# A change to a kernel

A Trainium2 kernel in raw Bass. Each change is traced through the code before it is run; then its result is given, and at the end why.

## The inputs

From the reference program:

~~~python
kernel_name = 'mk_decoder_preln_d2_seqx_r4_6996e3'
~~~

The reference program's inputs, by name, type and shape:

~~~text
x: float32 [32, 128, 256]
ctx_1024: float32 [32, 128, 256]
fside_BxS2_0: float32 [32, 128]
L0_attn_Wq: float32 [256, 256]
L0_attn_bq: float32 [256]
L0_attn_Wk: float32 [256, 256]
L0_attn_bk: float32 [256]
L0_attn_Wv: float32 [256, 256]
L0_attn_bv: float32 [256]
L0_attn_Wo: float32 [256, 256]
L0_attn_bo: float32 [256]
L0_attn_scale: float32 [1]
L0_xattn_Wq_w: float32 [256, 256]
L0_xattn_Wq_b: float32 [256]
L0_xattn_Wk_w: float32 [256, 256]
L0_xattn_Wk_b: float32 [256]
L0_xattn_Wv_w: float32 [256, 256]
L0_xattn_Wv_b: float32 [256]
L0_ffn_router_w: float32 [256, 8]
L0_ffn_router_b: float32 [8]
L0_ffn_expert_w: float32 [8, 256, 256]
L0_ffn_expert_b: float32 [8, 256]
L1_attn_W_qkv: float32 [256, 768]
L1_attn_W_out: float32 [256, 256]
L1_xattn_Wq: float32 [256, 256]
L1_xattn_Wkv: float32 [256, 512]
L1_xattn_Wo: float32 [256, 256]
L1_xattn_q_norm_w: float32 [16]
L1_xattn_k_norm_w: float32 [16]
L1_ffn_clip_x: float32 [1]
L1_ffn_clip_down: float32 [1]
L1_ffn_w_gate: float32 [704, 256]
L1_ffn_w_up: float32 [704, 256]
L1_ffn_w_down: float32 [256, 704]
~~~

## The kernel

This version passes the check below. Parts that the changes do not touch are left out, as marked.

~~~python
import numpy as np
import concourse.bass as bass
from concourse import mybir
from contextlib import ExitStack
F32 = mybir.dt.float32
BF16 = mybir.dt.bfloat16
F32R = mybir.dt.float32r
U32 = mybir.dt.uint32
ALU = mybir.AluOpType
ACT = mybir.ActivationFunctionType
AX = mybir.AxisListType
B, S, D = 32, 128, 256
P = 128
KC = D // P
H, HD = 16, 16
HG = 4
E = 8
I = 704
IC = -(-I // P)
EPS = 1e-5
RMS_EPS = float(np.finfo(np.float32).eps)
QMAX = 127.0
# ... lines 23 to 28 stand in the diff
    if isinstance(value, int) and value <= 0:
        return
    eng.wait_ge(sem, value)
def pipeline(eng, body, depth, turn=2, count=B):
    last = count + depth - 1
# ... lines 34 to 50 left out
def seq(x, b):
    if isinstance(b, int):
        return x[:, b, :]
    return x[:, bass.ds(b, 1), :].rearrange("p a d -> p (a d)")
# ... lines 55 to 58 left out
class Norm:
    def __init__(self, ctx, nc, name, sem):
# ... lines 61 to 64 left out
        self.mean_done = sem("mean_done")
        self.eps_added = sem("eps_added")
        self.rstd_done = sem("rstd_done")
def norm_statistics(dve, n, k, x, b, par):
    waits(dve, n.rstd_done, b - 1)
    dve.bn_stats(n.stats[:, par, :], seq(x, b))
    dve.drain()
    dve.bn_aggr(n.mean_var[:, par, :], n.stats[:, par, :]).then_inc(n.mean_done, 1)
def norm_rstd(pool, n, k, b, par):
    pool.wait_ge(n.mean_done, b + 1)
    pool.tensor_tensor(n.var_eps[:, par, :], n.mean_var[:, par, 1:2], k.eps[:, 0:1], ALU.add).then_inc(n.eps_added, 1)
# ... lines 76 to 82 stand in the diff
    with ExitStack() as ctx:
        sems = []
        def sb(n, shape, dt=F32):
            return ctx.enter_context(nc.sbuf_tensor(f"{name}_{n}", shape, dt))
        def bank(n):
            return ctx.enter_context(nc.psum_tensor(f"{name}_{n}", [P, 512], F32))
        def sem(n):
            sems.append(ctx.enter_context(nc.semaphore(f"{name}_{n}")))
            return sems[-1]
        split = isinstance(w_in, tuple)
        rotated = rope is not None or batch_rope is not None
        late = batch_rope is not None
# ... lines 95 to 97 left out
        norm = Norm(ctx, nc, name, sem)
        xn = sb("xn", [P, 2, D])
        xn_t = sb("xn_t", [P, 2, KC, S], F32R if x_split else F32)
        if x_split:
            xn_low = sb("xn_low", [P, 2, KC, S], F32R)
            xn_low_done = sem("xn_low_done")
        if ctx_t is not None:
            c_t = sb("c_t", [P, 2, KC, S])
            c_loaded = [sem(f"c_loaded{i}") for i in range(2)]
            if split:
                c_high = sb("c_high", [P, 2, KC, S], F32R)
                c_low = sb("c_low", [P, 2, KC, S], F32R)
                c_high_done, c_low_done = sem("c_high_done"), sem("c_low_done")
        if rotated:
            qk = sb("qk", [P, 2 * D])
            by_cos = sb("by_cos", [P, 2 * D])
            by_sin = sb("by_sin", [P, 2 * D])
            qk_rot = sb("qk_rot", [P, 2 * D])
        if late:
# ... lines 117 to 130 stand in the diff
        o_n = sb("o_n", [P, D])
        o_t = sb("o_t", [P, KC, S])
        if by_position:
# ... lines 134 to 136 left out
        score_banks = [bank(f"scores{i}") for i in range(HG)]
        vm_bank, qk_bank, turn_bank, o_bank = map(bank, ("vm_bank", "qk_bank", "turn_bank", "o_bank"))
        v_p, neg_max_p = vm_bank[:, 0:D], vm_bank[:, D:D + S]
# ... lines 140 to 142 left out
        (v_ready, xn_done, xn_tp_done, xn_t_done, qk_p_done, v_p_done, v_done, qk_done, cos_done,
         sin_done, rot_done, qkt_p_done, qk_t_done, scores_done, max_done, high_done, parts_done,
         max_p_done, max_t_done, shifted, exp_done, zeroed, pv_done, o_wide_done, o_rows_done,
         share_done, o_n_done, o_tp_done, o_t_done, out_p_done, x_biased, x_done) = map(sem, (
# ... lines 147 to 155 left out
        if ctx_t is not None:
            @block.sync
            def _(sp):
                def load(b, par):
                    waits(sp, c_low_done if split else v_p_done, b - 1)
# ... lines 161 to 170 left out
        def _(pe):
            for s, n in loads:
                pe.wait_ge(s, n)
            def turn_x(b, par):
                pe.wait_ge(xn_done, b + 1)
                if late:
                    waits(pe, v_done, b - 1)
                    waits(pe, max_t_done, b - 3)
# ... lines 179 to 187 left out
            def project_qk(b, par):
                pe.wait_ge(xn_t_done, b + 1)
                waits(pe, qk_t_done if not rotated else squared if late else qk_done, b)
# ... lines 191 to 198 left out
                elif split:
# ... lines 200 to 203 left out
                    pe.wait_ge(c_high_done, b + 1)
                    for n, (left, right) in enumerate(((c_high, w_high), (c_high, w_low),
                                                       (c_low, w_high))):
                        if n == 2:
                            pe.wait_ge(c_low_done, b + 1)
# ... lines 209 to 219 left out
            def project_v(b, par):
                waits(pe, v_done, b)
                waits(pe, max_t_done, b - 1)
# ... lines 223 to 234 left out
                last.then_inc(v_p_done, 1)
            def turn_qk(b):
                pe.wait_ge(rot_done, b + 1)
# ... lines 238 to 247 left out
            def scores(b, par):
                waits(pe, exp_done, 4 * b)
                pe.wait_ge(qk_t_done, b + 1)
                for j in range(4):
                    for g in range(HG):
                        c, _, half = head_rows(group_heads(g)[j])
                        strip = slice(32 * g, 32 * g + 32)
                        last = pe.matmul(score_banks[g][:, j * S:(j + 1) * S],
                                         q_t[strip, par, c, :], k_t[strip, par, half, c, :],
                                         start=j == 0, stop=True, skip_group_check=True)
                        if (mask is None or mask_by_dve) and j == 3:
# ... lines 259 to 267 stand in the diff
                    for g in range(HG):
                        c, _, half = head_rows(group_heads(g)[j])
                        strip = slice(32 * g, 32 * g + 32)
                        pe.matmul(score_banks[g][:, j * S:(j + 1) * S],
                                  k_t[strip, par, half, c, :], q_t[strip, par, c, :],
                                  start=j == 0, stop=True, skip_group_check=True)
            def turn_max(b):
                pe.wait_ge(parts_done, b + 1)
                pe.wait_ge(v_done, upto(b + 2))
                if late:
                    pe.wait_ge(xn_t_done, upto(b + 4))
                pe.transpose(neg_max_p, neg_max_parts[:].rearrange("p g r -> p (g r)").bitcast(F32),
# ... lines 280 to 292 stand in the diff
                pe.wait_ge(v_done, b + 1)
                waits(pe, x_done, b)
                for h in range(H):
                    g, j, strip = h % 8 // 2, 2 * (h // 8) + h % 2, 32 * (h % 4)
                    last = pe.matmul(o_bank[strip:strip + 32, h // 4 * S:(h // 4 + 1) * S],
                                     v[:, vbuf, h, :], probs_t[:, g, j, :], start=True, stop=True,
                                     skip_group_check=True)
                    if h >= H - 4:
# ... lines 301 to 344 left out
        def _(dve):
            def head_max(b, g):
                dve.wait_ge(scores_done, 4 * b + g + 1)
# ... lines 348 to 354 left out
                else:
                    dve.tensor_reduce(neg_max[:, g, :],
                                      score_banks[g][:].rearrange("p (j s) -> p j s", j=4),
                                      axis=AX.X, op=ALU.max, negate=True).then_inc(max_done, 1)
# ... lines 359 to 371 left out
            def by_cosines(b, tab):
                dve.wait_ge(qk_done, b + 1)
                waits(dve, rot_done, b)
                cos = tab[:, 0:2 * HD].rearrange("p (a d) -> p a d", a=2)
                dve.tensor_tensor(by_cos[:].rearrange("p (a h d) -> p a h d", a=2, h=H),
                                  qk[:].rearrange("p (a h d) -> p a h d", a=2, h=H),
                                  cos[:, :, None, :].broadcast_to([P, 2, H, HD]),
                                  ALU.mult).then_inc(cos_done, 1)
            def body(t, phase, live):
                par, xp = phase % 2, (phase - XN) % 2
# ... lines 382 to 401 left out
                if live(QK) and late:
                    b = t - QK
                    dve.wait_ge(rms_done, b + 1)
                    dve.wait_ge(turned, b + 1)
                    waits(dve, qkt_p_done, b)
                    dve.tensor_tensor(qk_rot[:].rearrange("p (h d) -> p h d", d=HD),
                                      by_cos[:].rearrange("p (h d) -> p h d", d=HD),
                                      rms[:, :, None].broadcast_to([P, 2 * H, HD]),
                                      ALU.mult).then_inc(rot_done, 1)
# ... lines 411 to 413 left out
                if live(PR) and rotated and not late:
                    b = t - PR
                    dve.wait_ge(qk_p_done, b + 1)
# ... lines 417 to 423 stand in the diff
                    dve.reciprocal(share[:], o_rows[:, :, HD]).then_inc(share_done, 1)
                    dve.wait_ge(share_done, b + 1)
                    waits(dve, o_tp_done, b)
# ... lines 427 to 436 stand in the diff
                if live(XN) and x_split:
                    b = t - XN
                    dve.wait_ge(xn_t_done, b + 1)
                    waits(dve, v_p_done, b - 1)
# ... lines 441 to 454 stand in the diff
                    waits(dve, out_p_done, b)
                    dve.tensor_copy(o_t[:].rearrange("p c t -> p (c t)"), o_tp).then_inc(o_t_done, 1)
                if live(PR) and rotated:
                    b = t - PR
                    dve.wait_ge(sin_done, b + 1)
                    dve.wait_ge(cos_done, b + 1)
                    if not late:
                        waits(dve, qkt_p_done, b)
                        dve.tensor_tensor(qk_rot[:], by_cos[:], by_sin[:], ALU.add).then_inc(rot_done, 1)
                    else:
                        dve.tensor_tensor(by_cos[:], by_cos[:], by_sin[:], ALU.add).then_inc(turned, 1)
                if live(PR) and qkv_bias is not None:
                    b = t - PR
                    dve.wait_ge(v_p_done, b + 1)
# ... lines 469 to 471 left out
                    dve.tensor_tensor(v[:, (phase - PR) % 4, :, 0:HD],
                                      v_p.rearrange("p (h d) -> p h d", d=HD),
                                      qkv_bias[:, 2 * D:3 * D].rearrange("p (h d) -> p h d", d=HD),
                                      ALU.add).then_inc(v_done, 1)
# ... lines 476 to 478 left out
                if live(PV):
# ... lines 480 to 483 left out
                    dve.tensor_tensor(seq(x, b), out_p, seq(x, b), ALU.add).then_inc(x_done, 1)
# ... lines 485 to 489 left out
        def _(act):
# ... lines 491 to 495 left out
            def copy_qk_t(b, par):
                src = turn_bank if rotated else qk_bank
                act.wait_ge(qkt_p_done if rotated else qk_p_done, b + 1)
# ... lines 499 to 505 left out
            def body(t, phase, live):
                xp = (phase - XN) % 2
                if live(QK) and not late:
                    copy_qk_t(t - QK, (phase - QK) % 2)
                if live(XN) and ctx_t is not None and split:
                    b = t - XN
                    act.wait_ge(c_loaded[xp], 8 * (b - xp) + 16)
                    waits(act, v_p_done, b - 1)
                    act.activation(c_high[:, xp, :, :].rearrange("p c t -> p (c t)"),
                                   c_t[:, xp, :, :].rearrange("p c t -> p (c t)"), ACT.Copy
                                   ).then_inc(c_high_done, 1)
                if live(PV):
# ... lines 518 to 520 left out
                    act.activation(o_wide[:], o_bank[:], ACT.Copy).then_inc(o_wide_done, 1)
                if live(XN):
                    b = t - XN
                    act.wait_ge(xn_tp_done, b + 1)
                    waits(act, v_p_done, b - 1)
                    act.activation(xn_t[:, xp, :, :].rearrange("p c t -> p (c t)"), xn_tp,
                                   ACT.Copy).then_inc(xn_t_done, 1)
                if live(PR) and late:
                    b = t - PR
# ... lines 530 to 532 left out
                    act.activation(qk[:], qk_bank[:], ACT.Copy).then_inc(qk_done, 1)
                    waits(act, summed, b)
                    act.activation(squares[:], qk_bank[:], ACT.Square).then_inc(squared, 1)
                if live(SC):
# ... lines 537 to 543 stand in the diff
                    exps(t - SC, 0)
                if live(PV) and not turn_by_dve:
                    b = t - PV
                    act.wait_ge(o_tp_done, b + 1)
                    waits(act, out_p_done, b)
                    act.activation(o_t[:].rearrange("p c t -> p (c t)"), o_tp,
                                   ACT.Copy).then_inc(o_t_done, 1)
# ... lines 551 to 553 left out
                if live(PR) and qkv_bias is None:
                    b = t - PR
                    if isinstance(t, int) and t == PR:
                        act.wait_ge(v_ready, 2)
                    act.wait_ge(v_p_done, b + 1)
                    waits(act, pv_done, 4 * b - 12)
                    act.activation(v[:, (phase - PR) % 4, :, 0:HD],
                                   v_p.rearrange("p (h d) -> p h d", d=HD), ACT.Copy).then_inc(v_done, 1)
# ... lines 562 to 570 stand in the diff
                    pool.tensor_tensor(seq(x, b), seq(x, b), out_bias[:], ALU.add
                                       ).then_inc(x_biased, 1)
                if live(PR) and rotated:
                    b = t - PR
                    pool.wait_ge(qk_done, b + 1)
                    waits(pool, turned if late else rot_done, b)
                    tab = rope if not late else seq(batch_rope, b)
                    sin = tab[:, 2 * HD:4 * HD].rearrange("p (a f d) -> p a f d", a=2, f=2)
                    dst = by_sin[:].rearrange("p (a h f d) -> p a h f d", a=2, h=H, f=2)
                    src = qk[:].rearrange("p (a h f d) -> p a h f d", a=2, h=H, f=2)
                    for f in range(2):
                        last = pool.tensor_tensor(dst[:, :, :, f, :], src[:, :, :, 1 - f, :],
                                                  sin[:, :, f, :][:, :, None, :].broadcast_to(
                                                      [P, 2, H, HD // 2]), ALU.mult)
                    last.then_inc(sin_done, 1)
                if live(SC) and by_position:
                    b = t - SC
                    for g in range(HG):
                        pool.wait_ge(exp_done, 4 * b + g + 1)
                        pool.tensor_tensor(arrived[:, g:g + 1], k.eps[:, 0:1], k.eps[:, 0:1], ALU.add)
                        pool.affine_select(probs_t[:, g, :, :], probs_t[:, g, :, :], [[0, 4], [1, S]],
                                           ALU.is_ge, 0.0, base=0, channel_multiplier=-1
# ... lines 593 to 605 stand in the diff
        blocks.close()
        clear(nc, sems)
def context_attention(nc, name, x, k, w_in, q_bias, k_bias, v_bias, ctx_t, loads,
                      pool_after=None):
    with ExitStack() as ctx:
        sems = []
        def sb(n, shape, dt=F32):
            return ctx.enter_context(nc.sbuf_tensor(f"{name}_{n}", shape, dt))
        def bank(n):
            return ctx.enter_context(nc.psum_tensor(f"{name}_{n}", [P, 512], F32))
        def sem(n):
            sems.append(ctx.enter_context(nc.semaphore(f"{name}_{n}")))
            return sems[-1]
        norm = Norm(ctx, nc, name, sem)
        xn = sb("xn", [P, 2, D])
        xn_t = sb("xn_t", [P, 2, KC, S])
        c_t = sb("c_t", [P, 2, KC, S])
# ... lines 623 to 633 left out
        c_loaded = [sem(f"c_loaded{i}") for i in range(2)]
        (xn_done, xn_tp_done, xn_t_done, q_p_done, k_p_done, v_p_done, v_done, q_t_done, k_t_done,
         scores_done, max_done, exp_done, share_done, pt_p_done, pt_done, out_p_done, x_done) = map(
             sem, ("xn_done", "xn_tp_done", "xn_t_done", "q_p_done", "k_p_done", "v_p_done", "v_done",
# ... lines 638 to 655 left out
        def _(pe):
            for s, n in loads:
                pe.wait_ge(s, n)
            def body(t, phase, live):
# ... lines 660 to 668 left out
                if live(3):
# ... lines 670 to 672 left out
                    pe.transpose(pt_bank[:, 0:S], probs[:, other, :], k.ident[:]).then_inc(pt_p_done, 1)
                if live(2):
# ... lines 675 to 681 left out
                    last.then_inc(scores_done, 1)
                if live(1):
# ... lines 684 to 689 left out
                    last.then_inc(v_p_done, 1)
# ... lines 691 to 714 left out
        def _(dve):
            def body(t, phase, live):
# ... lines 717 to 722 left out
                if live(2):
                    b = t - 2
                    dve.wait_ge(scores_done, b + 1)
# ... lines 726 to 730 left out
                if live(1):
                    b = t - 1
                    dve.wait_ge(v_p_done, b + 1)
                    waits(dve, out_p_done, b - 3)
                    dve.tensor_tensor(v[:, (phase - 1) % 4, :], v_bank[:, 0:D], v_bias[:],
                                      ALU.add).then_inc(v_done, 1)
# ... lines 737 to 742 left out
                if live(1):
                    dve.wait_ge(q_p_done, b + 1)
                    waits(dve, scores_done, b - 1)
# ... lines 746 to 749 left out
                if live(2):
                    b = t - 2
                    dve.wait_ge(exp_done, b + 1)
                    dve.reciprocal(share[:, (phase - 2) % 4, :], total[:, par, :]).then_inc(share_done, 1)
                if live(3):
# ... lines 755 to 757 left out
                    dve.scalar_tensor_tensor(seq(x, b), out_bank[:, 0:D], share[:, (phase - 3) % 4, :],
                                             seq(x, b), ALU.mult, ALU.add).then_inc(x_done, 1)
            pipeline(dve, body, 4, 4)
        @block.scalar
        def _(act):
            def body(t, phase, live):
                par, other = phase % 2, 1 - phase % 2
                if live(1):
# ... lines 766 to 768 left out
                    act.activation(xn_t[:, other, :, :].rearrange("p c t -> p (c t)"),
                                   xn_tp, ACT.Copy).then_inc(xn_t_done, 1)
# ... lines 771 to 778 left out
                if live(1):
                    b = t - 1
                    act.wait_ge(k_p_done, b + 1)
                    waits(act, scores_done, b - 1)
# ... lines 783 to 797 left out
def experts(nc, name, x, k, w_router, router_bias, w_experts, expert_bias, loads,
            pool_after=None):
    with ExitStack() as ctx:
        sems = []
        def sb(n, shape, dt=F32):
            return ctx.enter_context(nc.sbuf_tensor(f"{name}_{n}", shape, dt))
        def bank(n):
            return ctx.enter_context(nc.psum_tensor(f"{name}_{n}", [P, 512], F32))
        def sem(n):
            sems.append(ctx.enter_context(nc.semaphore(f"{name}_{n}")))
            return sems[-1]
        norm = Norm(ctx, nc, name, sem)
# ... lines 810 to 826 left out
        (xn_done, xn_tp_done, xn_t_done, logits_p_done, logits_done, top_done, best_done, max_done,
         exp_done, best_f_done, gate_done, weight_done, weight_tp_done, weight_t_done, pair_done,
         bias_done, added, xn_high_done, xn_low_done) = map(sem, (
# ... lines 830 to 992 left out
UT = U * S
# ... lines 994 to 997 left out
def quantised_ffn(nc, name, x, k, w_gate, w_up, w_down, clips, out, loads):
    with ExitStack() as ctx:
        def sb(n, shape, dt=F32, c=ctx):
            return c.enter_context(nc.sbuf_tensor(f"{name}_{n}", shape, dt))
        def bank(n, c, dt=F32):
            return c.enter_context(nc.psum_tensor(f"{name}_{n}", [P, 2048 // (4 if dt == F32 else 2)], dt))
        def sem(n):
# ... lines 1005 to 1036 left out
        with ExitStack() as part:
# ... lines 1038 to 1043 left out
            scale = dict(gate=gate_scale, up=up_scale, down=down_scale)
# ... lines 1045 to 1092 left out
            def _(act):
                act.activation(exps[:], clips[:], ACT.Exp, scale=-1.0).then_inc(sig_exp, 1)
                for number, n in enumerate(names):
                    act.wait_ge(inverted, number + 1)
                    for c in range(shapes[n][1]):
                        last = act.activation(raw[n][:, c, :], raw[n][:, c, :], ACT.Copy, bias=ROUND,
                                              scale=inverse[n][:, c:c + 1])
# ... lines 1100 to 1123 left out
            def _(dve):
# ... lines 1125 to 1156 left out
                for c in range(KC):
                    dve.tensor_scalar(diagonal[:, c, :], k.ident[:], down_scale[:, c:c + 1], None,
                                      ALU.mult).then_inc(diag_done, 1)
# ... lines 1160 to 1180 left out
        with ExitStack() as part:
# ... lines 1182 to 1188 left out
            (zeroed, scaled, clipped, x_ints_done, x_turned2, x_ints_t_done, gate_done, up_done,
             silu_done, hidden_done, hidden_maxed, h_maxed, h_turned, h_taken, h_spread, sc) = map(
                 sem, ("zeroed", "scaled", "clipped", "x_ints_done", "x_turned2", "x_ints_t_done",
# ... lines 1192 to 1195 left out
            def _(pe):
                def body(t, par, live):
# ... lines 1198 to 1208 left out
                    if live(3):
                        u = t - 3
                        pe.wait_ge(x_ints_t_done, u + 1)
                        for i in range(IC):
                            n = IC * u + i
                            for w_t, banks, freed, done in (
# ... lines 1215 to 1222 left out
                                last.then_inc(done, 1)
# ... lines 1224 to 1226 left out
            def _(act):
                def body(t, par, live):
# ... lines 1229 to 1240 left out
                    if live(2):
# ... lines 1242 to 1244 left out
                        act.activation(x_ints_t[:, par, :, :].rearrange("p c t -> p (c t)"),
                                       turn_bank[:], ACT.Copy).then_inc(x_ints_t_done, 1)
                    if live(3):
                        silus(2, 4)
                    if live(0):
                        act.activation(unit(xn_all, t), unit(xn_all, t), ACT.Copy, bias=ROUND,
                                       scale=act_inverse[:, 0:1]).then_inc(scaled, 1)
# ... lines 1252 to 1265 left out
            def _(dve):
                dve.memset(hidden_max[:], 0.0).then_inc(zeroed, 1)
                dve.wait_ge(zeroed, 1)
                def body(t, par, live):
# ... lines 1270 to 1274 left out
                    if live(3):
                        u = t - 3
                        for i in range(IC):
# ... lines 1278 to 1288 left out
                            dve.scalar_tensor_tensor(dst, up_banks[i % 3][0:r, :],
                                                     up_scale[0:r, i:i + 1], silu[0:r, i % 3, :],
                                                     ALU.mult, ALU.mult).then_inc(hidden_done, 1)
# ... lines 1292 to 1302 left out
                dve.tensor_scalar(act_scale[:, 1:2], max_bank[:, P:P + 1], sig[:, 1:2], 1.0 / QMAX,
                                  ALU.mult, ALU.mult).then_inc(sc, 1)
# ... lines 1305 to 1309 left out
        with ExitStack() as part:
# ... lines 1311 to 1313 left out
            h_scaled, h_clipped, h_ints_done, down_done, addend_done, x_done = map(sem, (
                "h_scaled", "h_clipped", "h_ints_done", "down_done", "addend_done", "x_done"))
            stored = [sem(f"stored{i}") for i in range(UNITS)]
# ... lines 1317 to 1324 left out
            def _(dve):
                def body(t, par, live):
                    if live(0):
                        for r, lo, hi in parts:
                            h = hidden_part(t, r, lo, hi)
                            dve.tensor_scalar(h, h, act_inverse[0:r, 1:2], ROUND,
                                              ALU.mult, ALU.add).then_inc(h_scaled, 1)
# ... lines 1332 to 1337 left out
                    if live(1):
                        u = t - 1
                        for s in range(U):
# ... lines 1341 to 1343 left out
                            dve.tensor_tensor(addend[:, s, :], out_banks[s][:, 0:D], down_row[:],
                                              ALU.mult).then_inc(addend_done, 1)
# ... lines 1346 to 1359 left out
            def _(pe):
                def body(t, par, live):
                    pe.wait_ge(h_ints_done, 2 * t + 2)
                    for s in range(U):
                        waits(pe, addend_done, U * (t - 1) + s + 1)
                        for i in range(IC):
                            at = i * UT + s * S
# ... lines 1367 to 1389 left out
def decoder(nc, a, out):
    with ExitStack() as ctx:
        def sb(n, shape, dt=F32, c=ctx):
            return c.enter_context(nc.sbuf_tensor(n, shape, dt))
        def sem(n):
# ... lines 1395 to 1424 stand in the diff
            for n, shape in (("L0_attn_w_in", [P, KC, 3 * D]), ("L0_attn_w_out", [P, KC, D]),
                             ("L0_xattn_w_in", [P, KC, 3 * D]), ("L0_router", [P, KC, E]),
                             ("L0_experts", [P, KC, E * D]), ("L1_attn_w_in", [P, KC, 3 * D]),
                             ("L1_attn_w_out", [P, KC, D]), ("L1_xattn_w_in", [P, KC, 3 * D]),
                             ("L1_xattn_w_out", [P, KC, D])):
                weights[n] = big(f"{n}_sb", shape)
                loaded[n] = (sem(f"{n}_loaded"), 16)
# ... lines 1432 to 1439 left out
            for n in ("L0_attn_w_in", "L0_experts", "L1_xattn_w_in"):
                high[n] = big(f"{n}_high", list(weights[n].shape), F32R)
                low[n] = big(f"{n}_low", list(weights[n].shape), F32R)
                halved[n] = sem(f"{n}_halved")
# ... lines 1444 to 1451 left out
            with ExitStack() as part:
                scale = sb("l0_scale", [P, 1], F32, part)
# ... lines 1454 to 1460 left out
                small = [sem(f"small{i}") for i in range(10)]
                sin_angle, cos_angle, sin_done, chain = map(sem, ("sin_angle", "cos_angle",
# ... lines 1463 to 1475 left out
                row_loads = [sem(f"row{i}") for i in range(4)]
# ... lines 1477 to 1504 left out
                def _(dve):
                    steps = [0]
                    def step(instruction):
                        steps[0] += 1
                        instruction.then_inc(chain, 1)
                        dve.wait_ge(chain, steps[0])
# ... lines 1511 to 1523 stand in the diff
                    dve.tensor_scalar(norm_w[:, 1, :], norm_w[:, 1, :], HD ** 0.5, None, ALU.mult)
                    step(dve.tensor_tensor(angle[:], pos[:, :, None].broadcast_to([P, B, HD // 2]),
                                           table["freq"][:, None, :].broadcast_to([P, B, HD // 2]), ALU.mult))
                    step(dve.tensor_scalar(turns[:], angle[:], 1.0 / TWO_PI, ROUND, ALU.mult, ALU.add))
                    step(dve.tensor_scalar(turns[:], turns[:], -ROUND, None, ALU.add))
                    for part_of in PI_PARTS:
                        step(dve.scalar_tensor_tensor(angle[:], turns[:], -part_of, angle[:],
                                                      ALU.mult, ALU.add))
# ... lines 1532 to 1544 left out
                    half = HD // 2
                    for which in range(2):
                        for f in range(2):
                            w = norm_w[:, which, f * half:(f + 1) * half]
                            v = norm_w[:, which, (1 - f) * half:(2 - f) * half]
                            at = which * HD + f * half
                            dve.tensor_tensor(l1_rope[:, :, at:at + half], cosine[:],
                                              w[:, None, :].broadcast_to([P, B, half]), ALU.mult)
                            last = dve.tensor_tensor(
                                l1_rope[:, :, 2 * HD + at:2 * HD + at + half],
                                (minus_sine, sine)[f][:],
                                v[:, None, :].broadcast_to([P, B, half]), ALU.mult)
                    last.then_inc(k.constants_done, 1)
            w = weights
# ... lines 1559 to 1565 stand in the diff
            context_attention(nc, "l0x", x, k, w["L0_xattn_w_in"], l0_xattn_bq, l0_xattn_bk,
                              rows_of["L0_xattn_bv"], a["ctx_t"], [loaded["L0_xattn_w_in"]],
                              pool_after=lambda pool: halve(pool, "L0_experts", [1]))
            experts(nc, "l0f", x, k, w["L0_router"], rows_of["L0_router_b"], (high["L0_experts"], low["L0_experts"]),
                    expert_bias, [loaded["L0_router"], (halved["L0_experts"], 2 * KC)],
                    pool_after=lambda pool: halve(pool, "L1_xattn_w_in", range(KC)))
            heads_attention(nc, "l1a", x, k, w["L1_attn_w_in"], w["L1_attn_w_out"], mask=window, keep=table["keep"],
                            scale=HD ** -0.5, loads=[loaded["L1_attn_w_in"], loaded["L1_attn_w_out"]])
# ... lines 1574 to 1578 left out
PI_PARTS = [6.28125, float(np.float32(0.0019350051879882812)),
            float(TWO_PI - 6.28125 - np.float32(0.0019350051879882812))]
PI_BELOW = float(np.nextafter(np.float32(np.pi), np.float32(0)))
def constants():
    half = HD // 2
    freq = (10000.0 ** (-np.arange(0, HD, 2, dtype=np.float32) / np.float32(HD))).astype(np.float32)
    angle = (np.arange(S, dtype=np.float32)[:, None] * freq).astype(np.float32).astype(np.float64)
    cos, sin = np.cos(angle), np.sin(angle)
    rope = np.concatenate([cos, cos, cos, cos, -sin, sin, -sin, sin], 1).astype(np.float32)
# ... lines 1588 to 1597 stand in the diff
    import concourse.bacc as _bacc
    from concourse import mybir as _mybir
    from concourse.bass_utils import run_bass_kernel_spmd as _run
    i = {n: _np.asarray(v) for n, v in inputs.items()}
    order = _np.arange(D).reshape(H, HD // 2, 2).transpose(0, 2, 1).reshape(D)
# ... lines 1603 to 1637 left out
~~~

## The check

Each version is built for the chip and then run in the instruction-level simulator with its race detector on. The run must end, and the outputs must be finite and agree with the reference within bounds. A version can fail by a data race, a semaphore race, a deadlock, NaN or inf, wrong values, a read of memory that it has not written, or a refusal by the build. The simulator fills memory that was never written with NaN and refuses most reads of bytes that still belong to an earlier tile.

## Change 1, to the kernel above

~~~diff
--- before.py
+++ after.py
@@ -23,6 +23,8 @@
 ROUND = 1.5 * 2.0 ** 23
 TWO_PI = 2.0 * np.pi
 NEG = -1e30
+ROOT_GUESS = 1.83485e-20
+ROOT_STEPS = 12
 def rows(c):
     return min(P, I - c * P)
 def waits(eng, sem, value):
@@ -76,7 +78,7 @@
     pool.wait_ge(n.eps_added, b + 1)
     pool.tensor_tensor(n.rstd[:, par, :], n.var_eps[:, par, :], k.minus_half[:, 0:1],
                        ALU.pow).then_inc(n.rstd_done, 1)
-def heads_attention(nc, name, x, k, w_in, w_out, qkv_bias=None, out_bias=None, mask=None,
+def heads_attention(nc, name, x, k, w_in, w_out, qkv_bias=None, out_bias=None, mask=None, mask_from=(0, 0),
                     keep=None, mask_by_dve=False, rope=None, batch_rope=None, ctx_t=None, scale=1.0,
                     loads=(), x_arrives={}, pool_after=None):
     XN, PR, QK, SC, PV = 1, 2, 3, 4, 5
@@ -117,14 +119,18 @@
             squares = sb("squares", [P, 2 * D])
             sum_sq = sb("sum_sq", [P, 2 * H])
             rms = sb("rms", [P, 2 * H])
-            squared, summed, rms_eps, rms_done, turned = map(
-                sem, ("squared", "summed", "rms_eps", "rms_done", "turned"))
+            mean_sq = sb("mean_sq", [P, 2 * H])
+            half_sq = sb("half_sq", [P, 2 * H])
+            root = sb("root", [P, 2, 2 * H])
+            product = sb("product", [P, 2, 2 * H])
+            squared, summed, root_step, rms_done, turned = map(
+                sem, ("squared", "summed", "root_step", "rms_done", "turned"))
         q_t = sb("q_t", [P, 2, KC, S])
         k_t = sb("k_t", [P, 2, 2, KC, S])
         v = sb("v", [P, 4, H, 2 * HD])
         neg_max = sb("neg_max", [P, HG, 4])
         neg_max_parts = sb("neg_max_parts", [P, HG, 2 * HD], F32R)
-        neg_max_t = sb("neg_max_t", [P, S], F32R)
+        neg_max_t = sb("neg_max_t", [P, 2, S], F32R)
         probs_t = sb("probs_t", [P, HG, 4, S])
         o_wide = sb("o_wide", [P, 4 * S])
         share = sb("share", [P, H])
@@ -259,9 +265,15 @@
                             last.then_inc(scores_done, 1)
                 if mask is not None and not mask_by_dve:
                     for g in range(HG):
-                        pe.matmul(score_banks[g][:], k.ident_bf[:],
-                                  mask[:, None, :].broadcast_to([P, 4, S]), start=False, stop=True,
-                                  skip_group_check=True).then_inc(scores_done, 1)
+                        for half in (1, 0):
+                            a = (g + half) % 2
+                            part, lo = slice(64 * a, 64 * a + 64), mask_from[half]
+                            out = score_banks[g][64 * half:64 * half + 64, :].rearrange(
+                                "p (j s) -> p j s", j=4)
+                            last = pe.matmul(out[:, :, lo:S], k.ident_bf[part, part],
+                                             mask[part, a ^ half, None, lo:S].broadcast_to([64, 4, S - lo]),
+                                             start=False, stop=True, skip_group_check=True)
+                        last.then_inc(scores_done, 1)
             def scores_turned(b, par):
                 pe.wait_ge(max_done, 4 * b + 4)
                 for j in range(4):
@@ -280,13 +292,13 @@
                              k.ident[:]).then_inc(max_p_done, 1)
             def add_max(b):
                 pe.wait_ge(max_t_done, b + 1)
-                for j in range(4):
+                for j in range(2):
                     for g in range(HG):
                         strip = slice(32 * g, 32 * g + 32)
-                        last = pe.matmul(score_banks[g][:, j * S:(j + 1) * S], k.pick[strip, j, :],
-                                         neg_max_t[strip, :], start=False, stop=True,
-                                         skip_group_check=True)
-                        if j == 3:
+                        last = pe.matmul(score_banks[g][:, 2 * j * S:2 * (j + 1) * S],
+                                         k.pick[strip, j, :], neg_max_t[strip, :, :],
+                                         start=False, stop=True, skip_group_check=True)
+                        if j == 1:
                             last.then_inc(shifted, 1)
             def weighted_values(b, vbuf):
                 pe.wait_ge(exp_done if mask is None else zeroed, 4 * b + 4)
@@ -417,7 +429,6 @@
                     waits(dve, sin_done, b)
                     dve.tensor_tensor(qk[:], qk_bank[:], qkv_bias[:, 0:2 * D],
                                       ALU.add).then_inc(qk_done, 1)
-                    by_cosines(b, rope)
                 if live(PV):
                     b = t - PV
                     dve.wait_ge(o_rows_done, b + 1)
@@ -427,10 +438,12 @@
                     dve.tensor_tensor(o_n[:].rearrange("p (h d) -> p h d", d=HD), o_rows[:, :, 0:HD],
                                       share[:, :, None].broadcast_to([P, H, HD]), ALU.mult
                                       ).then_inc(o_n_done, 1)
+                if live(PR) and rotated and not late:
+                    by_cosines(t - PR, rope)
                 if live(PR) and late:
                     b = t - PR
                     dve.wait_ge(squared, b + 1)
-                    waits(dve, rms_done, b)
+                    waits(dve, root_step, ROOT_STEPS * b - ROOT_STEPS + 1)
                     dve.tensor_reduce(sum_sq[:], squares[:].rearrange("p (h d) -> p h d", d=HD),
                                       axis=AX.X, op=ALU.add).then_inc(summed, 1)
                     by_cosines(b, seq(batch_rope, b))
@@ -441,14 +454,6 @@
                     dve.tensor_tensor(xn_low[:, xp, :, :].rearrange("p c t -> p (c t)"), xn_tp,
                                       xn_t[:, xp, :, :].rearrange("p c t -> p (c t)").bitcast(F32),
                                       ALU.subtract).then_inc(xn_low_done, 1)
-                if live(XN) and split and late:
-                    b = t - XN
-                    dve.wait_ge(c_high_done, b + 1)
-                    waits(dve, v_p_done, b - 1)
-                    dve.tensor_tensor(c_low[:, xp, :, :].rearrange("p c t -> p (c t)"),
-                                      c_t[:, xp, :, :].rearrange("p c t -> p (c t)"),
-                                      c_high[:, xp, :, :].rearrange("p c t -> p (c t)").bitcast(F32),
-                                      ALU.subtract).then_inc(c_low_done, 1)
                 if live(PV) and turn_by_dve:
                     b = t - PV
                     dve.wait_ge(o_tp_done, b + 1)
@@ -537,7 +542,9 @@
                     b = t - SC
                     act.wait_ge(max_p_done, b + 1)
                     waits(act, shifted, 4 * b)
-                    act.activation(neg_max_t[:], neg_max_p, ACT.Copy).then_inc(max_t_done, 1)
+                    for j, kept in enumerate((k.even_parts, k.odd_parts)):
+                        last = act.activation(neg_max_t[:, j, :], neg_max_p, ACT.Copy, scale=kept)
+                    last.then_inc(max_t_done, 1)
                 if live(QK) and late:
                     copy_qk_t(t - QK, (phase - QK) % 2)
                 if live(SC):
@@ -562,9 +569,46 @@
             pipeline(act, body, PV + 1, 4)
         @block.gpsimd
         def _(pool):
+            def inverse_root(b):
+                done = ROOT_STEPS * b
+                pool.wait_ge(summed, b + 1)
+                pool.tensor_scalar(mean_sq[:], sum_sq[:], HD * RMS_EPS, None, ALU.add
+                                   ).then_inc(root_step, 1)
+                pool.wait_ge(root_step, done + 1)
+                pool.tensor_scalar(root[:, 0, :].bitcast(U32), mean_sq[:].bitcast(U32), 1, 0x7FFFFFFF,
+                                   ALU.logical_shift_right, ALU.bitwise_xor).then_inc(root_step, 1)
+                pool.tensor_scalar(half_sq[:], mean_sq[:], -0.5, None, ALU.mult).then_inc(root_step, 1)
+                pool.wait_ge(root_step, done + 2)
+                pool.tensor_scalar(root[:, 1, :], root[:, 0, :], ROOT_GUESS, None, ALU.mult
+                                   ).then_inc(root_step, 1)
+                at = done + 4
+                for i in range(3):
+                    was = root[:, (i + 1) % 2, :]
+                    pool.wait_ge(root_step, at)
+                    pool.tensor_tensor(product[:, 0, :], was, half_sq[:], ALU.mult).then_inc(root_step, 1)
+                    pool.wait_ge(root_step, at + 1)
+                    pool.tensor_tensor(product[:, 1, :], product[:, 0, :], was, ALU.mult
+                                       ).then_inc(root_step, 1)
+                    pool.wait_ge(root_step, at + 2)
+                    at += 3
+                    if i < 2:
+                        pool.scalar_tensor_tensor(root[:, i % 2, :], product[:, 1, :], 1.5, was,
+                                                  ALU.add, ALU.mult).then_inc(root_step, 1)
+                    else:
+                        waits(pool, rot_done, b)
+                        pool.scalar_tensor_tensor(rms[:], product[:, 1, :], 1.5, was,
+                                                  ALU.add, ALU.mult).then_inc(rms_done, 1)
             def body(t, phase, live):
                 if live(0):
                     norm_rstd(pool, norm, k, t, phase % 2)
+                if live(XN) and split and late:
+                    b = t - XN
+                    pool.wait_ge(c_high_done, b + 1)
+                    waits(pool, v_p_done, b - 1)
+                    pool.tensor_tensor(c_low[:, (phase - XN) % 2, :, :].rearrange("p c t -> p (c t)"),
+                                      c_t[:, (phase - XN) % 2, :, :].rearrange("p c t -> p (c t)"),
+                                      c_high[:, (phase - XN) % 2, :, :].rearrange("p c t -> p (c t)").bitcast(F32),
+                                      ALU.subtract).then_inc(c_low_done, 1)
                 if live(XN) and out_bias is not None:
                     b = t - XN
                     pool.wait_ge(xn_done, b + 1)
@@ -593,13 +637,7 @@
                                            ).then_inc(zeroed, 1)
                 if live(PR) and late:
                     b = t - PR
-                    pool.wait_ge(summed, b + 1)
-                    pool.tensor_tensor(sum_sq[:], sum_sq[:], k.rms_eps[:], ALU.add
-                                       ).then_inc(rms_eps, 1)
-                    pool.wait_ge(rms_eps, b + 1)
-                    waits(pool, rot_done, b)
-                    pool.tensor_tensor(rms[:], sum_sq[:], k.minus_half[:, 0:2 * H],
-                                       ALU.pow).then_inc(rms_done, 1)
+                    inverse_root(b)
             pipeline(pool, body, PV + 1, 4)
             if pool_after is not None:
                 pool_after(pool)
@@ -1395,30 +1433,29 @@
             return ctx.enter_context(nc.semaphore(n))
         x = sb("x_all", [P, B, D])
         k = Constants()
-        at, widths = 0, (("ident", P), ("causal", S), ("window", S), ("even_rows", 1),
-                         ("odd_rows", 1), ("iota", E), ("l0_rope", 4 * HD), ("freq", HD // 2), ("pick", 4),
+        at, widths = 0, (("ident", P), ("causal", 2 * S), ("window", 2 * S), ("even_rows", 1),
+                         ("odd_rows", 1), ("iota", E), ("l0_rope", 4 * HD), ("freq", HD // 2), ("pick", 2), ("even_parts", 1), ("odd_parts", 1),
                          ("keep", S))
         tables = sb("tables", [P, sum(w for _, w in widths)])
         table = {}
         for n, w in widths:
             table[n] = tables[:, at:at + w]
             at += w
-        k.ident, k.even_rows, k.odd_rows, k.iota = (
-            table[n] for n in ("ident", "even_rows", "odd_rows", "iota"))
+        k.ident, k.even_rows, k.odd_rows, k.iota, k.even_parts, k.odd_parts = (
+            table[n] for n in ("ident", "even_rows", "odd_rows", "iota", "even_parts", "odd_parts"))
         k.ident_bf = sb("ident_bf", [P, P], BF16)
-        k.pick = sb("pick", [P, 4, S], F32R)
+        k.pick = sb("pick", [P, 2, S], F32R)
         k.ones = sb("ones", [P, P])
         k.minus_half = sb("minus_half", [P, 2 * H])
         k.eps = sb("eps", [P, 1])
-        k.rms_eps = sb("rms_eps", [P, 2 * H])
         clips = sb("clips", [P, 2])
         x_loaded = [sem("x_loaded0"), sem("x_loaded1")]
         k.constants_done = sem("constants_done")
         with ExitStack() as early:
             def big(n, shape, dt=F32):
                 return sb(n, shape, dt, early)
-            causal = big("causal", [P, S], BF16)
-            window = big("window", [P, S], BF16)
+            causal = big("causal", [P, 2, S], BF16)
+            window = big("window", [P, 2, S], BF16)
             l0_rope = table["l0_rope"]
             l1_rope = big("l1_rope", [P, B, 4 * HD])
             weights, loaded = {}, {}
@@ -1511,13 +1548,12 @@
                     dve.memset(k.ones[:], 1.0)
                     dve.memset(k.minus_half[:], -0.5)
                     dve.memset(k.eps[:], EPS)
-                    dve.memset(k.rms_eps[:], HD * RMS_EPS)
                     for s in small[0:5]:
                         dve.wait_ge(s, 16)
                     dve.tensor_copy(k.ident_bf[:], k.ident[:])
-                    dve.tensor_copy(k.pick[:], table["pick"][:, :, None].broadcast_to([P, 4, S]))
-                    dve.tensor_copy(causal[:], table["causal"])
-                    dve.tensor_copy(window[:], table["window"])
+                    dve.tensor_copy(k.pick[:], table["pick"][:, :, None].broadcast_to([P, 2, S]))
+                    dve.tensor_copy(causal[:], table["causal"].rearrange("p (a s) -> p a s", a=2))
+                    dve.tensor_copy(window[:], table["window"].rearrange("p (a s) -> p a s", a=2))
                     for lo in (0, 2 * HD):
                         dve.tensor_scalar(l0_rope[:, lo:lo + HD], l0_rope[:, lo:lo + HD], scale[:],
                                           None, ALU.mult)
@@ -1559,7 +1595,7 @@
             heads_attention(nc, "l0a", x, k, (high["L0_attn_w_in"], low["L0_attn_w_in"]),
                             w["L0_attn_w_out"],
                             qkv_bias=rows_of["L0_attn_bias"], out_bias=rows_of["L0_attn_bo"],
-                            mask=causal, rope=l0_rope,
+                            mask=causal, mask_from=(0, S // 2), rope=l0_rope,
                             loads=[(halved["L0_attn_w_in"], 2 * KC), loaded["L0_attn_w_out"]],
                             x_arrives={0: x_loaded[0], 4: x_loaded[1]},
                             pool_after=lambda pool: halve(pool, "L0_experts", [0]))
@@ -1588,10 +1624,12 @@
     q, key = np.arange(S)[:, None], np.arange(S)[None, :]
     odd = (np.arange(P) // HD % 2).astype(np.float32)[:, None]
     return {"tables": np.concatenate([
-        np.eye(P), np.where(key > q, NEG, 0.0), np.where((key > q) | (key <= q - 64), NEG, 0.0),
+        np.eye(P), *(np.where((key > at) | (key <= at - width), NEG, 0.0)
+                     for width in (S, 64) for at in (q, (q + S // 2) % S)),
         1 - odd, odd, np.broadcast_to(np.arange(E), (P, E)), rope,
         np.broadcast_to(freq, (P, half)),
-        np.isin(np.arange(P)[:, None] % (2 * HD) - np.arange(4), (0, 4)),
+        np.isin(np.arange(P)[:, None] % (2 * HD) - 2 * np.arange(2), (0, 1, 4, 5)),
+        1 - np.arange(P)[:, None] % 2, np.arange(P)[:, None] % 2,
         np.where((key.T > q.T) | (key.T <= q.T - 64), 0.0, 2.0)], 1).astype(np.float32)}
 def kernel(**inputs):
     import numpy as _np
~~~

### Trace

1. The diff, hunk by hunk.
- Constants `ROOT_GUESS` and `ROOT_STEPS = 12`; new argument `mask_from`.
- Late buffers `mean_sq`, `half_sq`, `root`, `product`; semaphore `root_step` replaces `rms_eps`.
- `neg_max_t` becomes [P, 2, S].
- The mask matmul splits into two 64x64 tiles per bank.
- `add_max` runs two 256-column matmuls per bank instead of four of 128.
- `by_cosines` (non-late) moves below the PV block on DVE.
- DVE's guard on `sum_sq` becomes a `root_step` wait.
- `c_low` moves from DVE to Pool.
- ACT writes `neg_max_t` in two scaled copies.
- Pool computes `rms` by a bit guess and three Newton steps.
- Tables, `pick`, `causal` and `window` change shape; `k.rms_eps` goes.

2. Mask contents. The host emits, for width S then 64, rows at q, then at (q+64)%128. Widths 2S and 2S match, in the order causal, window. For g=0, half=1: a=1, partitions 64..127, variant `a ^ half`=0, so row q=64+i. For g=0, half=0: a=0, variant 0, row i. For g=1, half=1: a=0, variant 1, and partition i holds q=i+64. For g=1, half=0: a=1, variant 1, and partition 64+i holds q=i. All four land on output row 64*half+i. Causal uses lo=64 for half 1: queries 64..127 mask no key below 64, so nothing is lost. Window keeps (0, 0), which its left edge needs.

3. Accumulation bits. Scores open each bank with `start=j == 0` over all 128 rows, and j=1..3 fill the remaining columns. The Trainium skill's PSUM page says a later matmul without the clear adds where the bit is set, so both 64-row halves add. The output AP [64, 4, 64] or [64, 4, 128] stays in one 2 KiB bank, and start partitions 0 and 64 are legal tile positions.

4. Can two row tiles collide in one bank? Halves 1 and 0 of one g use different row tiles in the same bank, but quadrants 2-3 against 0-1. The measured collision is per bank and quadrant, and measured traffic to different quadrants of one bank was clean; the vendor's sentence on row tiles is stricter and names the whole bank. Against the scores: bank 0's j=3 matmul on rows 0..31 precedes mask g=0, half=1 on rows 64..127, which shares rows with the intervening scores of g=2 and g=3. Those start after bank 0's j=3 and have the same 128 columns. The Trainium skill's TensorE page has matmuls start and complete in program order, so `last.then_inc(scores_done, 1)` covers both halves. Some residual risk stays.

5. `add_max`. Old pick j took rows j and j+4 of each 32. New pick 0 takes rows 0, 1, 4, 5; pick 1 takes 2, 3, 6, 7. Slot 0 keeps even rows: 0 and 4 for j=0, 2 and 6 for j=1. Slot 1 keeps 1 and 5, then 3 and 7. Columns `2 * j * S` onward hold heads 2j and 2j+1, so each head gets its own two parts. Scaling by 1 or 0 is exact. `shifted` still rises 4 per b, at j==1, matching `waits(act, shifted, 4 * b)`.

6. The ACT copies. A [P, 1] scale with `ACT.Copy` already occurs in `act.activation(raw[n][:, c, :], ..., scale=inverse[n][:, c:c + 1])`. Only the second copy increments `max_t_done`; ScalarE is a strict FIFO, so the first is finished too. `vm_bank` is then reusable as before. The columns `even_parts` and `odd_parts` sit in `tables` after pick (2) and before keep on both sides. The load itself is left out, but the setup's DVE waits on `small[0:5]` before using the other tables.

7. `by_cosines` moved. Could DVE now block in PV on something that needs `cos_done`? The consumer, the `qk_rot` add giving `rot_done`, already stood after the PV block. Thus nothing outside DVE receives rotation data later relative to PV than the order allowed. Its own waits, `qk_done` b+1 and `rot_done` b, are met by earlier DVE instructions. No cycle arises.

8. Count of `root_step`. Mean 1, root guess bits 2, half 3, scaled guess 4. i=0: 5, 6, 7. i=1: 8, 9, 10. i=2: 11, 12, and then `rms_done`. Total 12, equal to the constant. For b=0 the waits are 1, 2, 4, 5, 6, 7, 8, 9, 10, 11, 12; for b=1 add 12; for b=31 the last is 384. At done+2 two instructions may be in flight, but both are Pool's. Each Q7 core is FIFO and an instruction completes when all cores have finished, so increments arrive in order.

9. Hazards around these buffers. DVE writes `sum_sq` for b after `ROOT_STEPS * b - ROOT_STEPS + 1`: at b=0 it is -11 and skipped if an int, at b=1 it is 1, and at b=2 it is 13. Each is the mean step of b-1, the only reader of `sum_sq`. Then `root[:, 1, :]` is read by the final `rms` step, which has no `root_step` increment. The next b writes it after waiting for its own mean and bits, later in the same FIFO; completion of those implies `rms` completed on every core. The same holds for `product`. Every cross-step read has a wait in front. `rms` is overwritten only after `waits(pool, rot_done, b)`, DVE's read of b-1.

10. Numerics. For x=1, 0x3F800000 shifted is 0x1FC00000; xor gives 0x603FFFFF, about 5.53e19, times the guess constant 1.015. For x=2: 0x5FFFFFFF gives 0.677 against 0.7071. For x=1.5: 0.846 against 0.8165. Errors near 4% become about 0.24%, then 1e-5, then below fp32 precision. The update `(product + 1.5) * was` with half_sq = -0.5x is the right Newton form. The argument is at least 16 eps, so the bit pattern is an ordinary positive float.

11. Is the bit step legal on Pool? Both operators are bit operators on U32 views of 4-byte data. The raw-bit rule, immediates as raw 32-bit patterns, is stated for VectorE. For Pool's `tensor_scalar` bit operators and for `scalar_tensor_tensor` the Trainium skill does not say. If 0x7FFFFFFF were rounded to fp32 the guess would turn negative and the results wrong. No printed line shows such a rounding, so the question stays open as the largest uncertainty.

12. `c_low` on Pool. The waits moved with it: `c_high_done` b+1 and `v_p_done` b-1. Reading `c_t` is covered since ACT waited on `c_loaded` before raising `c_high_done`. SP reloads after `c_low_done`. Both inputs and the output are SBUF, so Pool's lack of PSUM is harmless. Deadlock? At turn t Pool waits for ACT's turn-t `c_high`, b=t-1. ACT's turn t-1 needs `rot_done` for b=t-4, from `rms_done` that Pool issued in turn t-2, and `summed` from DVE. None needs Pool's turn t. DVE loses waits whose data it no longer touches.

13. Space: tables about +1 KiB, `pick` -1 KiB, `neg_max_t` +512 B, masks +512 B, late buffers +768 B. Growth is small, and the total cannot be formed here.

14. Weighing. Layouts, counts and orderings close. The riskiest new access is the pair of 64-row mask tiles in one bank, closed by disjoint quadrants and by `last.then_inc(scores_done, 1)` in PE order. The open point is Pool's acceptance of the bit operators. The forecast is a pass, with a build refusal the next most likely result.

Verdict before the run: it passes the check (chance of passing: 75 in 100).

### Result

The version was refused by the build.

~~~text
AssertionError: tensor_scalar on nc.gpsimd: op0=logical_shift_right and op1=bitwise_xor must each be one of bypass, add, subtract, mult, max, min, is_equal, is_gt, is_ge, is_le, is_lt, the Pool engine's TENSOR_SCALAR op set (neuron-cc: NCC_IXCG966 "Instruction engine check failed (Pool)"; a bit-vector op pair is a Vector-engine-only form there, NCC_IBIR766). not_equal and the bit-vector ops run on nc.vector.tensor_scalar; divide, pow, mod and abs_max on neither engine's tensor_scalar
  line 641, in _: pipeline(pool, body, PV + 1, 4)
  line 39, in pipeline: body(t, t % turn, lambda s, t=t: 0 <= t - s < count)
  line 640, in body: inverse_root(b)
  line 578, in inverse_root: pool.tensor_scalar(root[:, 0, :].bitcast(U32), mean_sq[:].bitcast(U32), 1, 0x7FFFFFFF,
~~~

## Trying a fix

Step 11 left this open. The message refuses `logical_shift_right` with `bitwise_xor` in `inverse_root`'s `pool.tensor_scalar`, because both lie outside Pool's list. A repair can supply nearly the same guess bits using listed operators; `mult` and `add` on the U32 value do so without moving work to DVE.

~~~diff
--- before.py
+++ after.py
@@ -576,6 +576,6 @@
                                    ).then_inc(root_step, 1)
                 pool.wait_ge(root_step, done + 1)
-                pool.tensor_scalar(root[:, 0, :].bitcast(U32), mean_sq[:].bitcast(U32), 1, 0x7FFFFFFF,
-                                   ALU.logical_shift_right, ALU.bitwise_xor).then_inc(root_step, 1)
+                pool.tensor_scalar(root[:, 0, :].bitcast(U32), mean_sq[:].bitcast(U32), -0.5, 2.0 ** 31,
+                                   ALU.mult, ALU.add).then_inc(root_step, 1)
                 pool.tensor_scalar(half_sq[:], mean_sq[:], -0.5, None, ALU.mult).then_inc(root_step, 1)
                 pool.wait_ge(root_step, done + 2)
~~~

Both operators are now listed. For x=1 the result is 0x60400000, one above the former 0x603FFFFF. Fp32 rounding moves the bits by about a hundred at most, far below the 4% guess error. Counts, waits and space stay unchanged. The risks are whether Pool converts U32 by value both ways, and a refusal of `scalar_tensor_tensor` on Pool that this refusal hid. A pass is likelier than either. Chance of passing: 66 in 100.

The patched version was refused by the build.

~~~text
ValueError: I-10229: Engine Pool is invalid for TensorScalarPtr instruction. Must be DVE. A scalar_tensor_tensor runs only on the Vector engine (DVE), and the compiler refuses the program. Use nc.vector.scalar_tensor_tensor
  line 641, in _: pipeline(pool, body, PV + 1, 4)
  line 39, in pipeline: body(t, t % turn, lambda s, t=t: 0 <= t - s < count)
  line 640, in body: inverse_root(b)
  line 595, in inverse_root: pool.scalar_tensor_tensor(root[:, i % 2, :], product[:, 1, :], 1.5, was,
~~~

### A second try, on top of the first

The build got past the guess at line 578, so that fault is gone; another that it hid now shows. The message says that `scalar_tensor_tensor` runs only on DVE. The change's `inverse_root` issues it on Pool, at line 595 for `root[:, i % 2, :]` and again in the `else` branch for `rms`. Both must go. Pool's accepted forms can supply `(product + 1.5) * was`: an `add` by `tensor_scalar` into `product[:, 0, :]`, free once the second product has completed, then a `mult` by `tensor_tensor`. Moving the step to DVE would need waits both ways in each round. Each round gains one `root_step` increment. The total becomes 4 + 4 + 4 + 3 = 15, and DVE's guard on `sum_sq` follows through `ROOT_STEPS`.

~~~diff
--- before.py
+++ after.py
@@ -25,5 +25,5 @@
 NEG = -1e30
 ROOT_GUESS = 1.83485e-20
-ROOT_STEPS = 12
+ROOT_STEPS = 15
 def rows(c):
     return min(P, I - c * P)
@@ -572,4 +572,5 @@
             def inverse_root(b):
                 done = ROOT_STEPS * b
+                waits(pool, rms_done, b)
                 pool.wait_ge(summed, b + 1)
                 pool.tensor_scalar(mean_sq[:], sum_sq[:], HD * RMS_EPS, None, ALU.add
@@ -579,5 +580,5 @@
                                    ALU.mult, ALU.add).then_inc(root_step, 1)
                 pool.tensor_scalar(half_sq[:], mean_sq[:], -0.5, None, ALU.mult).then_inc(root_step, 1)
-                pool.wait_ge(root_step, done + 2)
+                pool.wait_ge(root_step, done + 3)
                 pool.tensor_scalar(root[:, 1, :], root[:, 0, :], ROOT_GUESS, None, ALU.mult
                                    ).then_inc(root_step, 1)
@@ -591,12 +592,15 @@
                                        ).then_inc(root_step, 1)
                     pool.wait_ge(root_step, at + 2)
-                    at += 3
+                    pool.tensor_scalar(product[:, 0, :], product[:, 1, :], 1.5, None, ALU.add
+                                       ).then_inc(root_step, 1)
+                    pool.wait_ge(root_step, at + 3)
+                    at += 4
                     if i < 2:
-                        pool.scalar_tensor_tensor(root[:, i % 2, :], product[:, 1, :], 1.5, was,
-                                                  ALU.add, ALU.mult).then_inc(root_step, 1)
+                        pool.tensor_tensor(root[:, i % 2, :], product[:, 0, :], was, ALU.mult
+                                           ).then_inc(root_step, 1)
                     else:
                         waits(pool, rot_done, b)
-                        pool.scalar_tensor_tensor(rms[:], product[:, 1, :], 1.5, was,
-                                                  ALU.add, ALU.mult).then_inc(rms_done, 1)
+                        pool.tensor_tensor(rms[:], product[:, 0, :], was, ALU.mult
+                                           ).then_inc(rms_done, 1)
             def body(t, phase, live):
                 if live(0):
~~~

Pool now issues only `tensor_scalar` and `tensor_tensor` here. Waits run to done + 15, which the constant matches. The wait on `rms_done` keeps the next b off `product` and `root` until the last read ends, and done + 3 counts `half_sq` too; both wait on Pool's own issued work, so neither can deadlock. What remains is the simulator's U32 conversion, which the build did not test, and the mask tiles' bank rules. Chance of passing: 72 in 100.

The patched version passed the check.

The run confirms that Pool's accepted forms carry the whole root and that the values agree; the patched version was not run on a chip. The patch cures both refusals and keeps the root off DVE and free of `ALU.pow`. It gives up the bit operators and the fused Newton form. The waits on `rms_done` and for `done + 3` add order, and no run tested whether either is needed.

## Why change 1 failed

What the build accepts depends on the pair of instruction and engine. The first message gives the rule for `tensor_scalar` on `pool`, the GPSIMD engine: each operator must be in a fixed list of arithmetic operators and comparisons, and bit operators are outside it. The first instruction of `inverse_root`, an `ALU.add` on `sum_sq`, is in the list and got through.

The second message gives another rule, for the instruction itself: a `scalar_tensor_tensor` belongs to DVE whatever its operators are. The list for `tensor_scalar` therefore says nothing about it, although `ALU.add` and `ALU.mult` are in that list.

Before the change neither rule was touched. Pool added `k.rms_eps` and raised to `k.minus_half` with `pool.tensor_tensor`, the form that `norm_rstd` already uses.

On a chip. The build refuses this version, so no program exists and nothing reaches a chip.

The trace in hindsight. Step 11 reached both right lines and then let them go. It left Pool's bit operators and its `scalar_tensor_tensor` open, and the two refusals fell on exactly these. It opened by asking whether the step is legal on Pool, but the only failure it spelled out was a rounding of 0x7FFFFFFF, a wrong-value fault. Step 14 carried only the bit operators forward, named a build refusal as the next most likely result, yet forecast a pass and called the mask tiles the riskiest new access. Step 10's guess could not be emitted in its bit form; the patched version forms nearly the same bits by arithmetic.

The printed code gave a hint. Every Pool compute instruction it prints before the change is a `tensor_tensor` with add, mult or pow, or an `affine_select`; none uses a bit operator, and each printed `scalar_tensor_tensor` is on `dve`.

Step 13 omits the 128 bytes per partition freed by `k.rms_eps`. The counts in step 8 hold for the version it traced; the patched version counts 15.

To carry over. When arithmetic moves to GPSIMD, check that the engine accepts each instruction at all, and then each operator of each `tensor_scalar` against that engine's own op set; a bit trick documented for VectorE is not thereby allowed on Pool.
